# A change to a kernel

A Trainium2 kernel in raw Bass. Each change is traced through the code before it is run; then its result is given, and at the end why.

## The inputs

From the reference program:

~~~python
kernel_name = 'mk_vit_tower_cls_d1_tok_img1024_r4_31c033'
~~~

The reference program's inputs, by name, type and shape:

~~~text
x: float32 [64, 3, 96, 96]
cls_tok: float32 [1, 1, 256]
L0_tok_W: float32 [256, 768]
L0_tok_b: float32 [256]
L0_tok_pos_embd: float32 [1, 36, 256]
L0_attn_Wq: float32 [256, 256]
L0_attn_Wk: float32 [256, 256]
L0_attn_Wv: float32 [256, 256]
L0_attn_Wo: float32 [256, 256]
L0_ffn_gate_w: float32 [16, 256]
L0_ffn_gate_bias: float32 [16]
L0_ffn_w1: float32 [16, 128, 256]
L0_ffn_w2: float32 [16, 256, 128]
L0_ffn_w3: float32 [16, 128, 256]
L0_ffn_ws1: float32 [128, 256]
L0_ffn_ws2: float32 [256, 128]
L0_ffn_ws3: float32 [128, 256]
~~~

## The kernel

This version passes the check below.

~~~python
from contextlib import ExitStack
import numpy as np
import concourse.bass as bass
from concourse import mybir
ALU = mybir.AluOpType
ACT = mybir.ActivationFunctionType
AX = mybir.AxisListType
F32 = mybir.dt.float32
F32R = mybir.dt.float32r
BF16 = mybir.dt.bfloat16
P = 128
B, N, D = 64, 37, 256
HEADS, HD = 16, 16
PC = 6
E, TOPK = 16, 4
GROUPS, TOPG = 4, 2
ITERS = 8
IMGS = B // ITERS
TOK = IMGS * N
TILES = -(-TOK // P)
ROWS = [min(P, TOK - P * t) for t in range(TILES)]
PAIRS = IMGS // 2
HG = 8
NE = E + 1
EPS = 1e-5
NEG = -1e30
SPAN = 64 + N
FILL = {"next": 1, "norm1": 1, "v": 1, "att0a": 1, "att0b": 1, "att1a": 1, "att1b": 1, "att2a": 1, "att2b": 1,
        "att3a": 1, "att3b": 1, "att4a": 1, "att4b": 1, "wo": 1, "norm2": 1, "turn2": 1,
        "route0": 1, "route1": 1, "route2": 1}
assert sum(FILL.values()) == NE + 2
SPLIT = {"turn1": (0, 1, 2), "v": (3,), "att0a": (4,), "att0b": (5,), "att1a": (6,), "att1b": (7, 8), "att2a": (9,),
         "att2b": (10, 11), "att3a": (12,), "att3b": (13, 14), "att4a": (15,), "att4b": (16,)}
assert sum(SPLIT.values(), ()) == tuple(range(NE))
def build(nc, xT, wpT, pos, bias, wqkvo, gateT, gbias, wexp, ident, causal, hmask, vmask, below, out, comb_dram):
    with ExitStack() as ctx:
        def sb(name, shape, dt=F32):
            return ctx.enter_context(nc.sbuf_tensor(name, shape, dt))
        wp_s = sb("wp_s", [P, PC, D])
        tab = sb("tab", [P, TILES, D])
        w_s = sb("w_s", [P, 4, 2, D])
        gate_s = sb("gate_s", [P, 2, E])
        gb_s = sb("gb_s", [P, TILES, E])
        wexp_h = sb("wexp_h", [P, NE, 6, P], F32R)
        wexp_l = sb("wexp_l", [P, NE, 6, P], F32R)
        id_s = sb("id_s", [P, P])
        idb_s = sb("idb_s", [P, SPAN], BF16)
        causal_s = sb("causal_s", [P, HG, N], BF16)
        hmask_s = sb("hmask_s", [P, HG])
        vmask_s = sb("vmask_s", [2 * N, 2])
        below_s = sb("below_s", [P, E, E])
        half_s = sb("half_s", [P, 1])
        eps_s = sb("eps_s", [P, 1])
        shared_s = sb("shared_s", [P, 1])
        x_s = sb("x_s", [P, PC, TOK])
        h_nat = sb("h_nat", [P, TILES, D])
        xn = sb("xn", [P, TILES, D])
        h2 = sb("h2", [P, TILES, D])
        hnT = h2[:].rearrange("p t d -> p (t d)")[:, 0:2 * TOK].rearrange("p (c t) -> p c t", c=2)
        turn = sb("turn", [P, 4 * TOK])
        tT = turn[:, 0:2 * TOK].rearrange("p (c t) -> p c t", c=2)
        v_sb = turn[0:2 * N, 0:PAIRS * D].rearrange("p (m d) -> p m d", d=D)
        st = sb("st", [P, 2, TILES, 6])
        mv = sb("mv", [P, 2, TILES, 2])
        ve = sb("ve", [P, 2, TILES])
        rstd = sb("rstd", [P, 2, TILES])
        qT = sb("qT", [P, 2, IMGS, N])
        kT = sb("kT", [P, 2, IMGS, N])
        oT = qT[:].rearrange("p g m t -> p g (m t)")
        work = sb("work", [P, 4 * HG * N + 2 * HEADS * N])
        bdk = work[:, 0:4 * HG * N].rearrange("p (g m n) -> p g m n", g=2, m=2)
        ex = work[:, 4 * HG * N:].rearrange("p (b h k) -> p b h k", b=2, h=HEADS)
        ecmp = work[:, 0:2 * TILES * E * E].rearrange("p (s t e f) -> p s t e f", s=2, t=TILES, e=E)
        causal_f = work[:, 0:HG * N].rearrange("p (h k) -> p h k", h=HG)
        tmp = sb("tmp", [P, 12 * P])
        th, s1, us, gs = (tmp[:, TOK * n:TOK * n + TOK] for n in range(4))
        bdv = sb("bdv", [2 * N, IMGS, D])
        nmax = sb("nmax", [P, 2, HEADS])
        rsum = sb("rsum", [P, 2, HEADS])
        rinv = sb("rinv", [P, 2, HEADS])
        ptT = sb("ptT", [2 * N, 8, 2, N])
        lg = sb("lg", [P, TILES, E])
        lg1 = sb("lg1", [P, TILES, E])
        sc = sb("sc", [P, TILES, E])
        biased = sb("biased", [P, TILES, E])
        gmax = sb("gmax", [P, TILES, GROUPS])
        gcmp = sb("gcmp", [P, 2, TILES, GROUPS, GROUPS])
        grank = sb("grank", [P, TILES, GROUPS])
        keep = sb("keep", [P, TILES, GROUPS])
        kneg = sb("kneg", [P, TILES, GROUPS])
        sm = sb("sm", [P, TILES, E])
        rank = sb("rank", [P, TILES, E])
        comb = sb("comb", [P, TILES, E])
        combT = sb("combT", [E, TOK])
        x_h = sb("x_h", [P, 2, 2, TOK], F32R)
        x_l = sb("x_l", [P, 2, 2, TOK], F32R)
        h2T = sb("h2T", [P, 2, 2, TOK])
        cb = sb("cb", [P, 2, 2, TOK])
        raw = [a.rearrange("p (c q) -> p c q", c=6) for a in
               (tmp[:, 0:6 * P], tmp[:, 6 * P:12 * P], cb[:].rearrange("p b e t -> p (b e t)")[:, 0:6 * P],
                h2T[:].rearrange("p b c t -> p (b c t)")[:, 0:6 * P])]
        SLOTS = len(raw)
        g_h = sb("g_h", [P, 2, TOK], F32R)
        g_l = sb("g_l", [P, 2, TOK], F32R)
        yo = sb("yo", [P, 2, TOK])
        front = [ctx.enter_context(nc.psum_tensor(f"front{b}", [P, 512], F32)) for b in range(4)]
        ps_h1, ps_h3, ps_y0, ps_y1 = (ctx.enter_context(nc.psum_tensor(n, [P, 512], F32))
                                      for n in ("ps_h1", "ps_h3", "ps_y0", "ps_y1"))
        names = """x_in w_in raw_in0 raw_in1 raw_in2 raw_in3 raw_h raw_l0 raw_l1 tab_sum init
        banks_zero wp_in table_in v_ok v_in patched h_ok h_stat h_agg h_var h_rstd xn_ok xT_ps hnT_ok qk_ps qk_ok v_ps bdv_ok
        bdk0 bdk1 s_ps s_max s_sub s_exp s_sum s_inv s_norm pt_ps pt_ok o_ps o_ok
        wo_ps h2_ok h2_stat h2_agg h2_var h2_rstd x2_ok t2_ps t2_ok xh_ok xl_ok lg_ps lg_exp
        route_step comb_ok ct_ps ct_ok cb_stored cb_in0 cb_in1
        h1_ps h3_ps th_ok s1_ok u_ok y_out g_ok gh_ok gl_ok y_ps yo_ok stored""".split()
        S = {n: ctx.enter_context(nc.semaphore(n)) for n in names}
        block = ctx.enter_context(nc.Block())
        TABLE_LOADS = 3
        CONST_LOADS = 7
        INITS = 6
        ROUTE_STEPS = 18
        PATCH_BANKS = (2, 3, 0)
        def tile(t):
            return slice(P * t, P * t + ROWS[t])
        def parity(buf, i):
            return buf[:, bass.ds(i % 2, 1)].rearrange("p b c t -> p (b c) t")
        def passes(slot):
            before = 0
            for name, n in FILL.items():
                if name == slot:
                    return range(before - 1, before - 1 + n)
                before += n
            return range(0)
        @block.sync
        def _(sp):
            sp.dma_start(wp_s[:], wpT).then_inc(S["wp_in"], 16)
            for dst, src in ((tab[:], pos), (h2[:], bias), (id_s[:], ident)):
                sp.dma_start(dst, src).then_inc(S["table_in"], 16)
            for dst, src in ((w_s[:], wqkvo), (causal_f, causal), (hmask_s[:], hmask), (vmask_s[:], vmask), (gate_s[:], gateT),
                             (gb_s[:], gbias), (below_s[:], below)):
                sp.dma_start(dst, src).then_inc(S["w_in"], 16)
            def load_experts(es):
                for e in es:
                    if e >= SLOTS:
                        sp.wait_ge(S[f"raw_l{e % 2}"], (e - SLOTS) // 2 + 1)
                    sp.dma_start(raw[e % SLOTS], wexp[:, e]).then_inc(S[f"raw_in{e % SLOTS}"], 16)
            def values(i):
                sp.wait_ge(S["v_ok"], (i + 1) * PAIRS)
                for r in range(2):
                    for im in range(2):
                        sp.dma_start(bdv[N * r:N * r + N].rearrange("t (p m) d -> t p m d", m=2)[:, :, im],
                                     v_sb[N * im:N * im + N]).then_inc(S["v_in"], 16)
            def next_images(i):
                sp.wait_ge(S["patched"], (i + 1) * TILES)
                sp.dma_start(x_s[:], xT[bass.ds(i + 1, 1)].rearrange("i p c t -> p (i c) t")) \
                    .then_inc(S["x_in"], 16)
            def weights_rows(i, first):
                sp.wait_ge(S["ct_ok"], i + 1)
                sp.dma_start(comb_dram[bass.ds(i, 1)].rearrange("i e t -> (i e) t"), combT[:]) \
                    .then_inc(S["cb_stored"], 16)
                if not first:
                    sp.wait_ge(S["yo_ok"], i)
                    sp.dma_start(out[:, :, bass.ds((i - 1) * TOK, TOK)], yo[:]).then_inc(S["stored"], 16)
                sp.wait_ge(S["cb_stored"], (i + 1) * 16)
            def spread(i, q, first):
                if q >= 2:
                    sp.wait_ge(S["g_ok"], i * NE + 2 * q - 1)
                elif not first:
                    sp.wait_ge(S["g_ok"], (i - 1) * NE + NE - 2 + 2 * q)
                src = comb_dram[bass.ds(i, 1), 2 * q:2 * q + 2].rearrange("i e t -> i (e t)")
                sp.dma_start(cb[:, q % 2].rearrange("p e t -> p (e t)"), src.to_broadcast([P, 2 * TOK])) \
                    .then_inc(S[f"cb_in{q % 2}"], 16)
            def iteration(i, first, more):
                weights_rows(i, first)
                for q in range(2):
                    spread(i, q, first)
                values(i + 1)
                if more:
                    next_images(i + 1)
                for q in range(2, E // 2):
                    spread(i, q, first)
            sp.sem_inc(S["stored"], 16)
            load_experts(range(SLOTS + 2))
            values(0)
            load_experts(range(SLOTS + 2, NE))
            next_images(0)
            for odd in range(2):
                sp.wait_ge(S[f"raw_l{odd}"], (NE + 1 - odd) // 2)
            iteration(0, True, True)
            with sp.Fori(1, ITERS - 2) as i:
                iteration(i, False, True)
            iteration(ITERS - 2, False, False)
            weights_rows(ITERS - 1, False)
            for q in range(E // 2):
                spread(ITERS - 1, q, False)
            for slot in range(2):
                sp.wait_ge(S[f"cb_in{slot}"], 16 * ITERS * E // 4)
            sp.wait_ge(S["yo_ok"], ITERS)
            sp.dma_start(out[:, :, (ITERS - 1) * TOK:ITERS * TOK], yo[:]).then_inc(S["stored"], 16)
            sp.wait_ge(S["stored"], 16 * (ITERS + 1))
        @block.gpsimd
        def _(pool):
            pool.memset(half_s[:], -0.5).then_inc(S["init"], 1)
            pool.memset(eps_s[:], EPS).then_inc(S["init"], 1)
            pool.memset(shared_s[:], 0.5).then_inc(S["init"], 1)
            pool.wait_ge(S["init"], INITS)
            pool.wait_ge(S["w_in"], 16 * CONST_LOADS)
            def weigh(j, k):
                pool.wait_ge(S["u_ok"], j * NE + k + 1)
                if k >= 1:
                    q = (k - 1) // 2
                    pool.wait_ge(S[f"cb_in{q % 2}"], 16 * (j * (E // 4) + q // 2 + 1))
                if k >= 1:
                    pool.wait_ge(S["gl_ok"], j * NE + k)
                weights = cb[:, (k - 1) // 2 % 2, (k - 1) % 2] if k else shared_s[:].to_broadcast([P, TOK])
                pool.tensor_tensor(gs, us, weights, ALU.mult).then_inc(S["g_ok"], 1)
            def experts(j, slot):
                if j is None:
                    for e in SPLIT.get(slot, ()):
                        if e % 2 == 0:
                            pool.wait_ge(S["raw_h"], e + 1)
                            pool.tensor_tensor(wexp_l[:, e], raw[e % SLOTS], wexp_h[:, e].bitcast(F32),
                                               ALU.subtract).then_inc(S["raw_l0"], 1)
                else:
                    for k in passes(slot):
                        if k + 1 < NE:
                            weigh(j, k + 1)
                    if slot == "route2":
                        pool.wait_ge(S["y_out"], j + 1)
                        pool.tensor_tensor(yo[:], yo[:], parity(h2T, j), ALU.add).then_inc(S["yo_ok"], 1)
            def rstds(i, which, tiles, agg, var, done):
                for t in tiles:
                    r = ROWS[t]
                    pool.wait_ge(S[agg], i * TILES + t + 1)
                    pool.tensor_tensor(ve[0:r, which, t:t + 1], mv[0:r, which, t, 1:2], eps_s[0:r],
                                       ALU.add).then_inc(S[var], 1)
                    pool.wait_ge(S[var], i * TILES + t + 1)
                    pool.tensor_tensor(rstd[0:r, which, t:t + 1], ve[0:r, which, t:t + 1], half_s[0:r],
                                       ALU.pow).then_inc(S[done], 1)
            def iteration(i, j, more):
                for slot in ("norm1", "turn1"):
                    experts(j, slot)
                def heads_apart(p):
                    if p == 0:
                        pool.wait_ge(S["qk_ok"], i * 4 + 4)
                    else:
                        pool.wait_ge(S["s_ps"], i * PAIRS + p)
                    pool.tensor_tensor(
                        bdk[:, 1].rearrange("p m (h k) -> p m h k", h=HG),
                        kT[:, 1, 2 * p:2 * p + 2, None, :].to_broadcast([P, 2, HG, N]),
                        hmask_s[:, None, :, None].to_broadcast([P, 2, HG, N]),
                        ALU.mult).then_inc(S["bdk1"], 1)
                heads_apart(0)
                experts(j, "v")
                for p in range(PAIRS + 1):
                    if p + 1 < PAIRS:
                        heads_apart(p + 1)
                    experts(j, f"att{p}a")
                    if p < PAIRS:
                        pool.wait_ge(S["s_inv"], i * PAIRS + p + 1)
                        pool.tensor_tensor(ex[0:SPAN, p % 2], ex[0:SPAN, p % 2],
                                           rinv[0:SPAN, p % 2, :, None].to_broadcast([SPAN, HEADS, N]),
                                           ALU.mult).then_inc(S["s_norm"], 1)
                    experts(j, f"att{p}b")
                experts(j, "wo")
                rstds(i, 1, range(TILES), "h2_agg", "h2_var", "h2_rstd")
                for slot in ("norm2", "turn2", "route0", "route1"):
                    experts(j, slot)
                if more:
                    rstds(i + 1, 0, range(2), "h_agg", "h_var", "h_rstd")
                experts(j, "route2")
                experts(i, "next")
                if more:
                    rstds(i + 1, 0, range(2, TILES), "h_agg", "h_var", "h_rstd")
            rstds(0, 0, range(TILES), "h_agg", "h_var", "h_rstd")
            iteration(0, None, True)
            with pool.Fori(1, ITERS - 1) as i:
                iteration(i, i - 1, True)
            iteration(ITERS - 1, ITERS - 2, False)
            for slot in list(FILL)[1:]:
                experts(ITERS - 1, slot)
        @block.scalar
        def _(act):
            act.dma_start(x_s[:], xT[0]).then_inc(S["x_in"], 16)
            def experts(j, slot):
                if j is None:
                    for e in SPLIT.get(slot, ()):
                        act.wait_ge(S[f"raw_in{e % SLOTS}"], 16 * (e // SLOTS + 1))
                        act.activation(wexp_h[:, e], raw[e % SLOTS], ACT.Copy).then_inc(S["raw_h"], 1)
                else:
                    for k in passes(slot):
                        if k + 1 < NE:
                            act.wait_ge(S["h1_ps"], j * NE + k + 2)
                            if k >= 0:
                                act.wait_ge(S["s1_ok"], j * NE + k + 1)
                            act.activation(th, ps_h1[:, 0:TOK], ACT.Tanh, scale=0.5).then_inc(S["th_ok"], 1)
                        if 0 <= k < NE:
                            act.wait_ge(S["g_ok"], j * NE + k + 1)
                            if k >= 2:
                                act.wait_ge(S["y_ps"], j * NE + k - 1)
                            act.activation(g_h[:, k % 2], gs, ACT.Copy).then_inc(S["gh_ok"], 1)
                    if slot == "route2":
                        act.wait_ge(S["y_ps"], (j + 1) * NE)
                        act.wait_ge(S["stored"], 16 * (j + 1))
                        act.activation(yo[:, 0], ps_y0[:, 0:TOK], ACT.Copy)
                        act.activation(yo[:, 1], ps_y1[:, 0:TOK], ACT.Copy).then_inc(S["y_out"], 1)
            def iteration(i, j):
                experts(j, "norm1")
                for t in range(TILES):
                    act.wait_ge(S["xT_ps"], i * TILES + t + 1)
                    act.activation(hnT[:, :, tile(t)],
                                   front[2 + t % 2][:, 0:2 * P].rearrange("p (c t) -> p c t", c=2)[:, :, 0:ROWS[t]],
                                   ACT.Copy).then_inc(S["hnT_ok"], 1)
                experts(j, "turn1")
                for n in range(4):
                    g, is_k = divmod(n, 2)
                    act.wait_ge(S["qk_ps"], i * 4 + n + 1)
                    act.activation((kT if is_k else qT)[:, g], front[n][:, 0:TOK].rearrange("p (m t) -> p m t", t=N),
                                   ACT.Copy, scale=1.0 if is_k else HD ** -0.5).then_inc(S["qk_ok"], 1)
                for p in range(PAIRS):
                    act.wait_ge(S["v_ps"], i * PAIRS + p + 1)
                    act.activation(v_sb[:, p], front[p][0:2 * N, 0:D], ACT.Copy).then_inc(S["v_ok"], 1)
                experts(j, "v")
                for p in range(PAIRS + 1):
                    experts(j, f"att{p}a")
                    if p < PAIRS:
                        act.wait_ge(S["s_sub"], i * PAIRS + p + 1)
                        act.activation(ex[0:SPAN, p % 2], ex[0:SPAN, p % 2], ACT.Exp).then_inc(S["s_exp"], 1)
                    if p >= 1:
                        q = p - 1
                        for hf in range(2):
                            act.wait_ge(S["pt_ps"], (i * PAIRS + q) * 2 + hf + 1)
                            act.activation(
                                ptT[:, 4 * hf:4 * hf + 4],
                                front[2 + hf][0:2 * N, :].rearrange("p (c m t) -> p c m t", c=4, m=2)[:, :, :, 0:N],
                                ACT.Copy).then_inc(S["pt_ok"], 1)
                    if p < PAIRS:
                        act.wait_ge(S["v_in"], (i + 1) * 64)
                        for odd in range(2):
                            vals = bdv[:, 2 * p:2 * p + 2].rearrange("t m (g o d) -> t (m g) o d", o=2, d=HD)[:, :, odd]
                            act.activation(vals, vals, ACT.Copy, scale=vmask_s[:, odd:odd + 1]).then_inc(S["bdv_ok"], 1)
                    experts(j, f"att{p}b")
                experts(j, "wo")
                experts(j, "norm2")
                if j is None:
                    act.wait_ge(S["raw_l1"], NE // 2)
                for t in range(TILES):
                    act.wait_ge(S["t2_ps"], i * TILES + t + 1)
                    turned = front[2 + t % 2][:].rearrange("p (c t) -> p c t", c=4)[:, :, 0:ROWS[t]]
                    act.activation(tT[:, :, tile(t)], turned[:, 2:4], ACT.Copy).then_inc(S["t2_ok"], 1)
                    act.activation(parity(h2T, i)[:, :, tile(t)], turned[:, 0:2], ACT.Copy).then_inc(S["t2_ok"], 1)
                act.wait_ge(S["w_in"], 16 * CONST_LOADS)
                act.wait_ge(S["t2_ok"], (i + 1) * TILES * 2)
                act.activation(parity(x_h, i), tT, ACT.Copy).then_inc(S["xh_ok"], 1)
                experts(j, "turn2")
                act.wait_ge(S["lg_ps"], i + 1)
                act.activation(lg[:], front[0][:, 0:TILES * E].rearrange("p (t e) -> p t e", e=E), ACT.Exp,
                               scale=-1.0).then_inc(S["lg_exp"], 1)
                for slot in ("route0", "route1", "route2"):
                    experts(j, slot)
                experts(i, "next")
                act.wait_ge(S["ct_ps"], i + 1)
                act.activation(combT[:], front[1][0:E, 0:TOK], ACT.Copy).then_inc(S["ct_ok"], 1)
            iteration(0, None)
            with act.Fori(1, ITERS) as i:
                iteration(i, i - 1)
            for slot in list(FILL)[1:]:
                experts(ITERS - 1, slot)
        @block.vector
        def _(dve):
            for b in front:
                dve.memset(b[:], 0.0).then_inc(S["banks_zero"], 1)
            dve.memset(xn[:], 0.0).then_inc(S["init"], 1)
            dve.wait_ge(S["table_in"], 16 * TABLE_LOADS)
            dve.tensor_tensor(tab[:], tab[:], h2[:], ALU.add).then_inc(S["tab_sum"], 1)
            dve.wait_ge(S["w_in"], 16 * CONST_LOADS)
            dve.tensor_copy(idb_s[:], id_s[:, 0:SPAN]).then_inc(S["init"], 1)
            dve.tensor_copy(causal_s[:], causal_f).then_inc(S["init"], 1)
            dve.wait_ge(S["tab_sum"], 1)
            def experts(j, slot):
                if j is None:
                    for e in SPLIT.get(slot, ()):
                        if e % 2 == 1:
                            dve.wait_ge(S["raw_h"], e + 1)
                            dve.tensor_tensor(wexp_l[:, e], raw[e % SLOTS], wexp_h[:, e].bitcast(F32),
                                              ALU.subtract).then_inc(S["raw_l1"], 1)
                    return
                for k in passes(slot):
                    if k + 1 < NE:
                        dve.wait_ge(S["th_ok"], j * NE + k + 2)
                        if k >= 0:
                            dve.wait_ge(S["u_ok"], j * NE + k + 1)
                        dve.scalar_tensor_tensor(s1, th, 1.0, ps_h1[:, 0:TOK], ALU.add,
                                                 ALU.mult).then_inc(S["s1_ok"], 1)
                    if 0 <= k < NE:
                        dve.wait_ge(S["gh_ok"], j * NE + k + 1)
                        if k >= 2:
                            dve.wait_ge(S["y_ps"], j * NE + k - 1)
                        dve.tensor_tensor(g_l[:, k % 2], gs, g_h[:, k % 2].bitcast(F32),
                                          ALU.subtract).then_inc(S["gl_ok"], 1)
                    if k + 1 < NE:
                        dve.wait_ge(S["s1_ok"], j * NE + k + 2)
                        dve.wait_ge(S["h3_ps"], j * NE + k + 2)
                        if k >= 0:
                            dve.wait_ge(S["g_ok"], j * NE + k + 1)
                        dve.tensor_tensor(us, s1, ps_h3[:, 0:TOK],
                                          ALU.mult).then_inc(S["u_ok"], 1)
            def norm_stats(i, t, which, bank, ps, other, res, pre):
                r = ROWS[t]
                dve.wait_ge(S[ps], i * TILES + t + 1)
                dve.tensor_tensor(res[0:r, t], front[bank][0:r, 0:D], other[0:r, t],
                                  ALU.add).then_inc(S[pre + "_ok"], 1)
                dve.wait_ge(S[pre + "_ok"], i * TILES + t + 1)
                dve.bn_stats(st[0:r, which, t], res[0:r, t]).then_inc(S[pre + "_stat"], 1)
                dve.wait_ge(S["w_in"], 16 * CONST_LOADS)
                dve.wait_ge(S[pre + "_stat"], i * TILES + t + 1)
                dve.bn_aggr(mv[0:r, which, t], st[0:r, which, t]).then_inc(S[pre + "_agg"], 1)
            def norm_apply(i, which, res, pre, done):
                for t in range(TILES):
                    r = ROWS[t]
                    dve.wait_ge(S[pre + "_agg"], i * TILES + t + 1)
                    dve.wait_ge(S[pre + "_rstd"], i * TILES + t + 1)
                    dve.tensor_scalar(xn[0:r, t], res[0:r, t], mv[0:r, which, t, 0:1],
                                      rstd[0:r, which, t:t + 1], ALU.subtract, ALU.mult).then_inc(S[done], 1)
            def embed_stats(i, t):
                norm_stats(i, t, 0, PATCH_BANKS[t], "patched", tab, h_nat, "h")
            def embed_apply(i):
                norm_apply(i, 0, h_nat, "h", "xn_ok")
            def iteration(i, j, more):
                experts(j, "norm1")
                experts(j, "turn1")
                def heads_apart(p):
                    if p == 0:
                        dve.wait_ge(S["qk_ok"], i * 4 + 4)
                    if p >= 1:
                        dve.wait_ge(S["s_ps"], i * PAIRS + p)
                    dve.tensor_tensor(
                        bdk[:, 0].rearrange("p m (h k) -> p m h k", h=HG),
                        kT[:, 0, 2 * p:2 * p + 2, None, :].to_broadcast([P, 2, HG, N]),
                        hmask_s[:, None, :, None].to_broadcast([P, 2, HG, N]),
                        ALU.mult).then_inc(S["bdk0"], 1)
                heads_apart(0)
                experts(j, "v")
                for p in range(PAIRS + 1):
                    if p < PAIRS:
                        dve.wait_ge(S["s_ps"], i * PAIRS + p + 1)
                        for g in range(2):
                            a = dve.tensor_reduce(nmax[0:SPAN, p % 2, HG * g:HG * g + HG],
                                                  front[g][0:SPAN, 0:HG * N].rearrange("p (h k) -> p h k", h=HG),
                                                  AX.X, ALU.max, negate=True)
                        a.then_inc(S["s_max"], 1)
                        dve.wait_ge(S["s_max"], i * PAIRS + p + 1)
                        if p >= 2:
                            dve.wait_ge(S["pt_ps"], (i * PAIRS + p - 1) * 2)
                        for g in range(2):
                            a = dve.tensor_tensor(
                                ex[0:SPAN, p % 2, HG * g:HG * g + HG],
                                front[g][0:SPAN, 0:HG * N].rearrange("p (h k) -> p h k", h=HG),
                                nmax[0:SPAN, p % 2, HG * g:HG * g + HG, None].to_broadcast([SPAN, HG, N]), ALU.add)
                        a.then_inc(S["s_sub"], 1)
                    experts(j, f"att{p}a")
                    if p + 1 < PAIRS:
                        heads_apart(p + 1)
                    if p < PAIRS:
                        dve.wait_ge(S["s_exp"], i * PAIRS + p + 1)
                        dve.tensor_reduce(rsum[0:SPAN, p % 2], ex[0:SPAN, p % 2], AX.X,
                                          ALU.add).then_inc(S["s_sum"], 1)
                        dve.wait_ge(S["s_sum"], i * PAIRS + p + 1)
                        dve.reciprocal(rinv[0:SPAN, p % 2], rsum[0:SPAN, p % 2]).then_inc(S["s_inv"], 1)
                    experts(j, f"att{p}b")
                    if p >= 1:
                        q = p - 1
                        dve.wait_ge(S["o_ps"], i * PAIRS + q + 1)
                        dve.tensor_copy(oT[:, :, 2 * N * q:2 * N * (q + 1)],
                                        front[2][:, 0:4 * N].rearrange("p (g t) -> p g t", g=2)) \
                            .then_inc(S["o_ok"], 1)
                experts(j, "wo")
                for t in range(TILES):
                    norm_stats(i, t, 1, t % 2, "wo_ps", h_nat, h2, "h2")
                norm_apply(i, 1, h2, "h2", "x2_ok")
                experts(j, "norm2")
                dve.wait_ge(S["w_in"], 16 * CONST_LOADS)
                dve.wait_ge(S["xh_ok"], i + 1)
                dve.tensor_tensor(parity(x_l, i), tT, parity(x_h, i).bitcast(F32),
                                  ALU.subtract).then_inc(S["xl_ok"], 1)
                experts(j, "turn2")
                r = i * ROUTE_STEPS
                dve.wait_ge(S["lg_exp"], i + 1)
                dve.tensor_scalar(lg1[:], lg[:], 1.0, None, ALU.add).then_inc(S["route_step"], 1)
                dve.wait_ge(S["route_step"], r + 1)
                dve.reciprocal(sc[:], lg1[:]).then_inc(S["route_step"], 1)
                dve.wait_ge(S["route_step"], r + 2)
                dve.tensor_tensor(biased[:], sc[:], gb_s[:], ALU.add).then_inc(S["route_step"], 1)
                dve.wait_ge(S["route_step"], r + 3)
                by_group = biased[:].rearrange("p t (g k) -> p (t g) k", g=GROUPS)
                dve.tensor_reduce(gmax[:].rearrange("p t g -> p (t g)"), by_group, AX.X, ALU.max).then_inc(S["route_step"], 1)
                dve.wait_ge(S["route_step"], r + 4)
                mine = gmax[:, :, :, None].to_broadcast([P, TILES, GROUPS, GROUPS])
                other = gmax[:, :, None, :].to_broadcast([P, TILES, GROUPS, GROUPS])
                lower = below_s[:, None, 0:GROUPS, 0:GROUPS].to_broadcast([P, TILES, GROUPS, GROUPS])
                dve.tensor_tensor(gcmp[:, 0], other, mine, ALU.is_gt)
                dve.tensor_tensor(gcmp[:, 1], other, mine, ALU.is_equal).then_inc(S["route_step"], 1)
                dve.wait_ge(S["route_step"], r + 5)
                dve.tensor_tensor(gcmp[:, 1], gcmp[:, 1], lower, ALU.mult).then_inc(S["route_step"], 1)
                dve.wait_ge(S["route_step"], r + 6)
                dve.tensor_tensor(gcmp[:, 0], gcmp[:, 0], gcmp[:, 1], ALU.add).then_inc(S["route_step"], 1)
                dve.wait_ge(S["route_step"], r + 7)
                dve.tensor_reduce(grank[:], gcmp[:, 0], AX.X, ALU.add).then_inc(S["route_step"], 1)
                dve.wait_ge(S["route_step"], r + 8)
                if j is not None and more:
                    embed_stats(i + 1, 0)
                experts(j, "route0")
                dve.tensor_scalar(keep[:], grank[:], float(TOPG), None, ALU.is_lt).then_inc(S["route_step"], 1)
                dve.wait_ge(S["route_step"], r + 9)
                dve.tensor_scalar(kneg[:], keep[:], -1.0, -NEG, ALU.add, ALU.mult).then_inc(S["route_step"], 1)
                dve.wait_ge(S["route_step"], r + 10)
                masked = sm[:].rearrange("p t (g k) -> p (t g) k", g=GROUPS)
                shape = [P, TILES * GROUPS, E // GROUPS]
                dve.tensor_tensor(masked, by_group,
                                  keep[:].rearrange("p t g -> p (t g)")[:, :, None].to_broadcast(shape), ALU.mult).then_inc(S["route_step"], 1)
                dve.wait_ge(S["route_step"], r + 11)
                dve.tensor_tensor(masked, masked,
                                  kneg[:].rearrange("p t g -> p (t g)")[:, :, None].to_broadcast(shape), ALU.add).then_inc(S["route_step"], 1)
                dve.wait_ge(S["route_step"], r + 12)
                experts(j, "route1")
                mine = sm[:, :, :, None].to_broadcast([P, TILES, E, E])
                other = sm[:, :, None, :].to_broadcast([P, TILES, E, E])
                lower = below_s[:, None, 0:E, 0:E].to_broadcast([P, TILES, E, E])
                dve.tensor_tensor(ecmp[:, 0], other, mine, ALU.is_gt)
                dve.tensor_tensor(ecmp[:, 1], other, mine, ALU.is_equal).then_inc(S["route_step"], 1)
                dve.wait_ge(S["route_step"], r + 13)
                dve.tensor_tensor(ecmp[:, 1], ecmp[:, 1], lower, ALU.mult).then_inc(S["route_step"], 1)
                dve.wait_ge(S["route_step"], r + 14)
                if j is None:
                    embed_stats(i + 1, 0)
                if more:
                    embed_stats(i + 1, 1)
                dve.tensor_tensor(ecmp[:, 0], ecmp[:, 0], ecmp[:, 1], ALU.add).then_inc(S["route_step"], 1)
                dve.wait_ge(S["route_step"], r + 15)
                dve.tensor_reduce(rank[:], ecmp[:, 0], AX.X, ALU.add).then_inc(S["route_step"], 1)
                dve.wait_ge(S["route_step"], r + 16)
                dve.tensor_scalar(rank[:], rank[:], float(TOPK), 0.5, ALU.is_lt, ALU.mult).then_inc(S["route_step"], 1)
                dve.wait_ge(S["route_step"], r + 17)
                dve.tensor_tensor(comb[:], rank[:], sc[:], ALU.mult).then_inc(S["route_step"], 1)
                experts(j, "route2")
                experts(i, "next")
                if more:
                    embed_stats(i + 1, 2)
                    embed_apply(i + 1)
            for t in range(TILES):
                embed_stats(0, t)
            embed_apply(0)
            iteration(0, None, True)
            with dve.Fori(1, ITERS - 1) as i:
                iteration(i, i - 1, True)
            iteration(ITERS - 1, ITERS - 2, False)
            for slot in list(FILL)[1:]:
                experts(ITERS - 1, slot)
        @block.tensor
        def _(pe):
            def patch(t):
                for c in range(PC):
                    m = pe.matmul(front[PATCH_BANKS[t]][0:ROWS[t], 0:D], x_s[:, c, tile(t)], wp_s[:, c],
                                  start=(c == 0), stop=(c == PC - 1))
                m.then_inc(S["patched"], 1)
            pe.wait_ge(S["banks_zero"], len(front))
            pe.wait_ge(S["x_in"], 16)
            pe.wait_ge(S["wp_in"], 16)
            for t in range(TILES):
                patch(t)
            pe.wait_ge(S["w_in"], 16 * CONST_LOADS)
            pe.wait_ge(S["init"], INITS)
            def split_product(o, stat_h, stat_l, mov_h, mov_l, first, last):
                pe.matmul(o, stat_h, mov_h, start=first, stop=False)
                pe.matmul(o, stat_h, mov_l, start=False, stop=False)
                return pe.matmul(o, stat_l, mov_h, start=False, stop=last)
            def up(j, k):
                for w, o in ((0, ps_h1), (1, ps_h3)):
                    if k >= 1 and w == 0:
                        pe.wait_ge(S["s1_ok"], j * NE + k)
                    if k >= 1 and w == 1:
                        pe.wait_ge(S["u_ok"], j * NE + k)
                    for d in range(2):
                        c = 2 * w + d
                        m = split_product(o[:, 0:TOK], wexp_h[:, k, c], wexp_l[:, k, c],
                                          parity(x_h, j)[:, d], parity(x_l, j)[:, d], d == 0, d == 1)
                    m.then_inc(S["h3_ps" if w else "h1_ps"], 1)
            def down(j, k):
                pe.wait_ge(S["gl_ok"], j * NE + k + 1)
                for d, o in ((0, ps_y0), (1, ps_y1)):
                    m = split_product(o[:, 0:TOK], wexp_h[:, k, 4 + d], wexp_l[:, k, 4 + d],
                                      g_h[:, k % 2], g_l[:, k % 2], k == 0, k == NE - 1)
                m.then_inc(S["y_ps"], 1)
            def experts(j, slot):
                if j is None:
                    return
                for k in passes(slot):
                    if k == -1:
                        pe.wait_ge(S["xl_ok"], j + 1)
                    if k + 1 < NE:
                        up(j, k + 1)
                    if 1 <= k <= NE:
                        down(j, k - 1)
            def iteration(i, j, more):
                experts(j, "norm1")
                for t in range(TILES):
                    pe.wait_ge(S["xn_ok"], i * TILES + t + 1)
                    if t >= 2:
                        pe.wait_ge(S["hnT_ok"], i * TILES + t - 1)
                    for c in range(2):
                        m = pe.transpose(front[2 + t % 2][:, P * c:P * c + P], xn[:, t, P * c:P * c + P], id_s[:])
                    m.then_inc(S["xT_ps"], 1)
                experts(j, "turn1")
                pe.wait_ge(S["hnT_ok"], (i + 1) * TILES)
                for n in range(4):
                    g, is_k = divmod(n, 2)
                    if n == 1 and j is not None:
                        pe.wait_ge(S["ct_ok"], i)
                    for c in range(2):
                        m = pe.matmul(front[n][:, 0:TOK], w_s[:, is_k, c, P * g:P * g + P], hnT[:, c],
                                      start=(c == 0), stop=(c == 1))
                    m.then_inc(S["qk_ps"], 1)
                for p in range(PAIRS):
                    pe.wait_ge(S["qk_ok"], i * 4 + p + 1)
                    for c in range(2):
                        m = pe.matmul(front[p][0:2 * N, 0:D], hnT[:, c, 2 * N * p:2 * N * (p + 1)], w_s[:, 2, c],
                                      start=(c == 0), stop=(c == 1))
                    m.then_inc(S["v_ps"], 1)
                experts(j, "v")
                for p in range(PAIRS + 1):
                    if p < PAIRS:
                        pe.wait_ge(S["bdk0"], i * PAIRS + p + 1)
                        pe.wait_ge(S["bdk1"], i * PAIRS + p + 1)
                        if p == 0:
                            pe.wait_ge(S["v_ok"], (i + 1) * PAIRS)
                        else:
                            pe.wait_ge(S["s_sub"], i * PAIRS + p)
                        for g in range(2):
                            pe.matmul(front[g][0:SPAN, 0:HG * N], idb_s[:], causal_s[:].rearrange("k h q -> k (h q)"),
                                      start=True, stop=False)
                            for im in range(2):
                                m = pe.matmul(front[g][64 * im:64 * im + N, 0:HG * N], qT[:, g, 2 * p + im],
                                              bdk[:, g, im], start=False, stop=True)
                        m.then_inc(S["s_ps"], 1)
                    experts(j, f"att{p}a")
                    if p >= 1:
                        q = p - 1
                        pe.wait_ge(S["s_norm"], i * PAIRS + q + 1)
                        if q >= 1:
                            pe.wait_ge(S["o_ok"], i * PAIRS + q)
                        for hf in range(2):
                            for c in range(4):
                                h = 8 * hf + 2 * c
                                m = pe.transpose(front[2 + hf][0:2 * N, P * c:P * c + SPAN],
                                                 ex[0:SPAN, q % 2, h:h + 2].rearrange("p h k -> p (h k)"),
                                                 id_s[0:SPAN, 0:SPAN])
                            m.then_inc(S["pt_ps"], 1)
                    experts(j, f"att{p}b")
                    if p >= 1:
                        pe.wait_ge(S["bdv_ok"], (i * PAIRS + q + 1) * 2)
                        for hf in range(2):
                            pe.wait_ge(S["pt_ok"], (i * PAIRS + q) * 2 + hf + 1)
                            for im in range(2):
                                for c in range(4):
                                    col = 2 * N * hf + N * im
                                    m = pe.matmul(front[2][32 * c:32 * c + 32, col:col + N],
                                                  bdv[:, 2 * q + im, P * hf + 32 * c:P * hf + 32 * c + 32],
                                                  ptT[:, 4 * hf + c, im], start=True, stop=True)
                        m.then_inc(S["o_ps"], 1)
                experts(j, "wo")
                pe.wait_ge(S["o_ok"], (i + 1) * PAIRS)
                for t in range(TILES):
                    if t >= 2:
                        pe.wait_ge(S["h2_ok"], i * TILES + t - 1)
                    for c in range(2):
                        m = pe.matmul(front[t % 2][0:ROWS[t], 0:D], oT[:, c, tile(t)], w_s[:, 3, c],
                                      start=(c == 0), stop=(c == 1))
                    m.then_inc(S["wo_ps"], 1)
                experts(j, "norm2")
                for t in range(TILES):
                    pe.wait_ge(S["x2_ok"], i * TILES + t + 1)
                    if t >= 2:
                        pe.wait_ge(S["t2_ok"], (i * TILES + t - 1) * 2)
                    for c in range(4):
                        src = h2 if c < 2 else xn
                        m = pe.transpose(front[2 + t % 2][:, P * c:P * c + P], src[:, t, P * (c % 2):P * (c % 2) + P],
                                         id_s[:])
                    m.then_inc(S["t2_ps"], 1)
                experts(j, "turn2")
                pe.wait_ge(S["t2_ok"], (i + 1) * TILES * 2)
                for t in range(TILES):
                    for c in range(2):
                        m = pe.matmul(front[0][0:ROWS[t], E * t:E * t + E], tT[:, c, tile(t)], gate_s[:, c],
                                      start=(c == 0), stop=(c == 1))
                m.then_inc(S["lg_ps"], 1)
                if more:
                    pe.wait_ge(S["x_in"], (i + 2) * 16)
                    patch(0)
                experts(j, "route0")
                if more:
                    patch(1)
                experts(j, "route1")
                if more:
                    pe.wait_ge(S["lg_exp"], i + 1)
                    patch(2)
                experts(j, "route2")
                experts(i, "next")
                pe.wait_ge(S["route_step"], (i + 1) * ROUTE_STEPS)
                for t in range(TILES):
                    m = pe.transpose(front[1][0:E, tile(t)], comb[0:ROWS[t], t], id_s[0:ROWS[t], 0:ROWS[t]])
                m.then_inc(S["ct_ps"], 1)
            iteration(0, None, True)
            with pe.Fori(1, ITERS - 1) as i:
                iteration(i, i - 1, True)
            iteration(ITERS - 1, ITERS - 2, False)
            for slot in list(FILL)[1:]:
                experts(ITERS - 1, slot)
def _lay_out(inp):
    def rows(a):
        return np.ascontiguousarray(a.reshape(-1, P, a.shape[-1]).transpose(1, 0, 2))
    def tiled(a):
        full = np.zeros((TILES * P, a.shape[-1]), a.dtype)
        full[:TOK] = a
        return np.ascontiguousarray(full.reshape(TILES, P, -1).transpose(1, 0, 2))
    x = inp["x"]
    G = x.shape[-1] // 16
    patches = x.reshape(B, 3, G, 16, G, 16).transpose(1, 3, 5, 0, 2, 4).reshape(PC * P, B, G * G)
    xT = np.zeros((PC * P, B, N), x.dtype)
    xT[:, :, 1:] = patches
    xT = xT.reshape(PC, P, ITERS, TOK).transpose(2, 1, 0, 3)
    pos = np.concatenate([inp["cls_tok"][0], inp["L0_tok_pos_embd"][0]])
    bias = np.zeros((N, D), x.dtype)
    bias[1:] = inp["L0_tok_b"]
    wqkvo = np.stack([rows(inp["L0_attn_" + n]) for n in ("Wq", "Wk", "Wv", "Wo")], axis=1)
    w1 = np.concatenate([inp["L0_ffn_ws1"][None], inp["L0_ffn_w1"]])
    w3 = np.concatenate([inp["L0_ffn_ws3"][None], inp["L0_ffn_w3"]])
    w2 = np.concatenate([inp["L0_ffn_ws2"][None], inp["L0_ffn_w2"]])
    up = np.stack([w1, w3], axis=1).reshape(NE, 2, P, 2, P).transpose(4, 0, 1, 3, 2).reshape(P, NE, 4, P)
    down = w2.transpose(2, 0, 1).reshape(P, NE, 2, P)
    ch = np.arange(D)
    causal = np.zeros((P, N))
    causal[:N] = causal[64:SPAN] = np.where(np.arange(N)[None, :] > np.arange(N)[:, None], NEG, 0.0)
    return {
        "xT": xT, "wpT": rows(inp["L0_tok_W"].T), "pos": tiled(np.tile(pos, (IMGS, 1))),
        "bias": tiled(np.tile(bias, (IMGS, 1))), "wqkvo": wqkvo, "gateT": rows(inp["L0_ffn_gate_w"].T),
        "gbias": np.broadcast_to(inp["L0_ffn_gate_bias"], (P, TILES, E)), "wexp": np.concatenate([up, down], axis=2),
        "ident": np.eye(P, dtype=np.float32),
        "causal": np.repeat(causal[:, None], HG, axis=1).astype(np.float32),
        "hmask": (np.arange(P)[:, None] // HD == np.arange(HG)).astype(np.float32),
        "vmask": (np.arange(2 * N)[:, None] // N == np.arange(2)).astype(np.float32),
        "below": np.broadcast_to(np.tri(E, k=-1, dtype=np.float32), (P, E, E)),
    }
def kernel(**inputs):
    import concourse.bacc as _bacc
    from concourse.bass_utils import run_bass_kernel_spmd as _run
    nc = _bacc.Bacc("TRN2", target_bir_lowering=False, num_devices=1)
    laid = _lay_out({k: np.asarray(v) for k, v in inputs.items()})
    arrays, args = {}, []
    for name, a in laid.items():
        a = np.ascontiguousarray(a)
        arrays[f"in_{name}_dram"] = a
        args.append(nc.dram_tensor(f"in_{name}_dram", a.shape, mybir.dt.from_np(a.dtype), kind="ExternalInput").ap())
    args.append(nc.dram_tensor("out_dram", (P, 2, B * N), F32, kind="ExternalOutput").ap())
    args.append(nc.dram_tensor("token_weights", (ITERS, E, TOK), F32, kind="Internal").ap())
    build(nc, *args)
    r = _run(nc, [arrays], core_ids=[0])
    got = r.results[0]["out_dram"]
    return np.ascontiguousarray(got.transpose(2, 1, 0)).reshape(B, N, D)
~~~

## The check

Each version is built for the chip and then run in the instruction-level simulator with its race detector on. The run must end, and the outputs must be finite and agree with the reference within bounds. A version can fail by a data race, a semaphore race, a deadlock, NaN or inf, wrong values, a read of memory that it has not written, or a refusal by the build. The simulator fills memory that was never written with NaN and refuses most reads of bytes that still belong to an earlier tile. The race detector takes semaphore waits and drains, with what follows from them, as order. Queue order serves between TensorE's matmuls and transposes, except in the row-tile case below; on another engine it does not order a compute instruction's write after an earlier compute instruction's read, whatever the distance. It also counts as data races, when nothing orders them, two engines on one PSUM bank and 32-partition quadrant, reads included; two matmuls from different row tiles of one tiling mode into one bank and quadrant; and two Pool instructions in which different Q7 cores both read or both write the same 16 partitions, the cores being counted from each operand's start partition. A wait on an engine's compute instruction covers its earlier compute instructions. Most reads of SBUF or PSUM bytes last written under another tensor's name are refused, padding included.

## Change 1, to the kernel above

~~~diff
--- before.py
+++ after.py
@@ -29,8 +29,7 @@
         "att3a": 1, "att3b": 1, "att4a": 1, "att4b": 1, "wo": 1, "norm2": 1, "turn2": 1,
         "route0": 1, "route1": 1, "route2": 1}
 assert sum(FILL.values()) == NE + 2
-SPLIT = {"turn1": (0, 1, 2), "v": (3,), "att0a": (4,), "att0b": (5,), "att1a": (6,), "att1b": (7, 8), "att2a": (9,),
-         "att2b": (10, 11), "att3a": (12,), "att3b": (13, 14), "att4a": (15,), "att4b": (16,)}
+SPLIT = {'turn1': (0, 1, 2), 'v': (3,), 'att0b': (4,), 'att1b': (5, 6), 'att2b': (7,), 'att3b': (8, 9), 'att4b': (10, 11), 'norm2': (12,), 'turn2': (13,), 'route0': (14, 15), 'route1': (16,)}
 assert sum(SPLIT.values(), ()) == tuple(range(NE))
 def build(nc, xT, wpT, pos, bias, wqkvo, gateT, gbias, wexp, ident, causal, hmask, vmask, below, out, comb_dram):
     with ExitStack() as ctx:
@@ -97,8 +96,7 @@
         h2T = sb("h2T", [P, 2, 2, TOK])
         cb = sb("cb", [P, 2, 2, TOK])
         raw = [a.rearrange("p (c q) -> p c q", c=6) for a in
-               (tmp[:, 0:6 * P], tmp[:, 6 * P:12 * P], cb[:].rearrange("p b e t -> p (b e t)")[:, 0:6 * P],
-                h2T[:].rearrange("p b c t -> p (b c t)")[:, 0:6 * P])]
+               (tmp[:, 0:6 * P], tmp[:, 6 * P:12 * P], cb[:].rearrange("p b e t -> p (b e t)")[:, 0:6 * P])]
         SLOTS = len(raw)
         g_h = sb("g_h", [P, 2, TOK], F32R)
         g_l = sb("g_l", [P, 2, TOK], F32R)
@@ -106,7 +104,7 @@
         front = [ctx.enter_context(nc.psum_tensor(f"front{b}", [P, 512], F32)) for b in range(4)]
         ps_h1, ps_h3, ps_y0, ps_y1 = (ctx.enter_context(nc.psum_tensor(n, [P, 512], F32))
                                       for n in ("ps_h1", "ps_h3", "ps_y0", "ps_y1"))
-        names = """x_in w_in raw_in0 raw_in1 raw_in2 raw_in3 raw_h raw_l0 raw_l1 tab_sum init
+        names = """x_in w_in raw_in0 raw_in1 raw_in2 raw_h raw_l tab_sum init
         banks_zero wp_in table_in v_ok v_in patched h_ok h_stat h_agg h_var h_rstd xn_ok xT_ps hnT_ok qk_ps qk_ok v_ps bdv_ok
         bdk0 bdk1 s_ps s_max s_sub s_exp s_sum s_inv s_norm pt_ps pt_ok o_ps o_ok
         wo_ps h2_ok h2_stat h2_agg h2_var h2_rstd x2_ok t2_ps t2_ok xh_ok xl_ok lg_ps lg_exp
@@ -141,7 +139,7 @@
             def load_experts(es):
                 for e in es:
                     if e >= SLOTS:
-                        sp.wait_ge(S[f"raw_l{e % 2}"], (e - SLOTS) // 2 + 1)
+                        sp.wait_ge(S["raw_l"], e - SLOTS + 1)
                     sp.dma_start(raw[e % SLOTS], wexp[:, e]).then_inc(S[f"raw_in{e % SLOTS}"], 16)
             def values(i):
                 sp.wait_ge(S["v_ok"], (i + 1) * PAIRS)
@@ -181,10 +179,10 @@
             sp.sem_inc(S["stored"], 16)
             load_experts(range(SLOTS + 2))
             values(0)
-            load_experts(range(SLOTS + 2, NE))
+            load_experts(range(SLOTS + 2, 2 * SLOTS))
             next_images(0)
-            for odd in range(2):
-                sp.wait_ge(S[f"raw_l{odd}"], (NE + 1 - odd) // 2)
+            load_experts(range(2 * SLOTS, NE))
+            sp.wait_ge(S["raw_l"], NE)
             iteration(0, True, True)
             with sp.Fori(1, ITERS - 2) as i:
                 iteration(i, False, True)
@@ -216,10 +214,9 @@
             def experts(j, slot):
                 if j is None:
                     for e in SPLIT.get(slot, ()):
-                        if e % 2 == 0:
-                            pool.wait_ge(S["raw_h"], e + 1)
-                            pool.tensor_tensor(wexp_l[:, e], raw[e % SLOTS], wexp_h[:, e].bitcast(F32),
-                                               ALU.subtract).then_inc(S["raw_l0"], 1)
+                        pool.wait_ge(S["raw_h"], e + 1)
+                        pool.tensor_tensor(wexp_l[:, e], raw[e % SLOTS], wexp_h[:, e].bitcast(F32),
+                                           ALU.subtract).then_inc(S["raw_l"], 1)
                 else:
                     for k in passes(slot):
                         if k + 1 < NE:
@@ -341,8 +338,6 @@
                     experts(j, f"att{p}b")
                 experts(j, "wo")
                 experts(j, "norm2")
-                if j is None:
-                    act.wait_ge(S["raw_l1"], NE // 2)
                 for t in range(TILES):
                     act.wait_ge(S["t2_ps"], i * TILES + t + 1)
                     turned = front[2 + t % 2][:].rearrange("p (c t) -> p c t", c=4)[:, :, 0:ROWS[t]]
@@ -357,6 +352,8 @@
                                scale=-1.0).then_inc(S["lg_exp"], 1)
                 for slot in ("route0", "route1", "route2"):
                     experts(j, slot)
+                if j is None:
+                    act.wait_ge(S["raw_l"], NE)
                 experts(i, "next")
                 act.wait_ge(S["ct_ps"], i + 1)
                 act.activation(combT[:], front[1][0:E, 0:TOK], ACT.Copy).then_inc(S["ct_ok"], 1)
@@ -378,11 +375,6 @@
             dve.wait_ge(S["tab_sum"], 1)
             def experts(j, slot):
                 if j is None:
-                    for e in SPLIT.get(slot, ()):
-                        if e % 2 == 1:
-                            dve.wait_ge(S["raw_h"], e + 1)
-                            dve.tensor_tensor(wexp_l[:, e], raw[e % SLOTS], wexp_h[:, e].bitcast(F32),
-                                              ALU.subtract).then_inc(S["raw_l1"], 1)
                     return
                 for k in passes(slot):
                     if k + 1 < NE:
~~~

### Trace

Step 1. The hunks, in order.
- SPLIT: new slot map. Expert 3 in v, 4 in att0b, 5-6 att1b, 7 att2b, 8-9 att3b, 10-11 att4b, 12 norm2, 13 turn2, 14-15 route0, 16 route1.
- raw: three slots (two halves of `tmp`, then `cb`); `h2T` is dropped.
- names: raw_in3, raw_l0 and raw_l1 go, raw_l comes.
- load_experts: the wait becomes `raw_l >= e - SLOTS + 1`.
- SP tail: loads 5, then next_images(0), then loads 6..16, then raw_l >= 17.
- Pool: all 17 subtractions, each incrementing raw_l.
- ACT: the raw_l1 wait before the t2 copies goes; a raw_l >= 17 wait comes before `experts(i, "next")`.
- DVE: its odd subtractions and their raw_h waits go.

Step 2. Names and coverage. The assert on SPLIT wants 0..16 in order: 0,1,2 | 3 | 4 | 5,6 | 7 | 8,9 | 10,11 | 12 | 13 | 14,15 | 16, which holds. ACT and Pool both call `experts(j, slot)` for every one of these slots, in the same order. No printed line still uses raw_in3, raw_l0 or raw_l1. The odd subtraction on Pool has the same SBUF operands and dtypes as the even one, so no PSUM operand reaches Pool.

Step 3. Slot reuse. e=3 overwrites slot 0 after raw_l >= 1. Pool's increment for e=0 follows its read, and that instruction waited `raw_h >= 1`, so the ACT read is also covered. A middle trip, e=10, takes slot 1 after raw_l >= 8, meaning e=7 is finished, which is the slot's last user. e=16 takes slot 1 after raw_l >= 14, e=13 finished. ACT waits `16 * (e // SLOTS + 1)`: e=3 wants raw_in0 >= 32, e=16 wants raw_in1 >= 96 (loads 1,4,7,10,13,16, six loads). Each slot has one DMA in flight, because the preceding load was consumed before the next is issued. raw_l is incremented by Pool alone, so no mixture of increments meets a wait.

Step 4. Can the loads deadlock? SP issues 0..2, then 3 and 4 after raw_l 1 and 2, both from Pool's turn1. ACT's turn1 needs only loads 0..2. values(0) wants v_ok 4; ACT makes the V copies before its "v" slot, and those need PE only. ACT at p=0 waits v_in 64, and SP has nothing left before values(0) except loads 3 and 4. Load 5 wants raw_l 3. next_images(0) wants patched 3, met before iteration 0. Load 6 wants raw_l 4 (e=3, slot v), and ACT uses it in att1b.

Step 5. The later loads. Load 7 wants raw_l 5 (e=4, att0b); 8 and 9 want 6 and 7 (att1b), used in att3b; 10 and 11 want 8 and 9 (e=7 att2b, e=8 att3b), used in att4b. Load 12 wants 10 (e=9, att3b), used in norm2. Load 13 wants 11 (e=10, att4b), used in turn2. Loads 14 and 15 want 12 and 13 (att4b, norm2), used in route0. Load 16 wants 14 (turn2), used in route1. Every need lies in an earlier slot. For pairs inside a slot, such as 8,9 or 14,15, the wait never names the same slot's own expert. No cycle there.

Step 6. Do the new Pool slots block another chain? Pool's norm2 comes after the h2 rstds, so DVE's x2_ok does not depend on it. ACT's norm2 conversion of e=12 needs Pool only up to e=9. Pool's route1 precedes `rstds(i + 1, 0, range(2), ...)` and needs ACT's e=16, which follows lg_ps; PE reaches lg_ps from t2_ok. ACT then waits raw_l 17, which Pool reaches without anything from ACT beyond raw_h 17. SP's raw_l 17 wait precedes weights_rows(0), which wants ct_ok 1, later in ACT. PE's x_in 32 was issued before load 6. The chain finishes.

Step 7. Does PE read weights before they exist? Previously xl_ok carried all of wexp; now experts 12..16 may be late. up(0,0) waits xl_ok 1 and reads expert 0. Its wexp_h is earlier ACT work than xh_ok. Its wexp_l is Pool work before the h2_rstd increments, which DVE waited on before x2_ok and xl_ok. up(0,1) begins with `s1_ok >= 1`; s1 waited th_ok 1, and ACT issued th only after raw_l >= 17. So experts 1..16, high and low, are behind that chain. down(0,0) follows gl_ok 1, later still.

Step 8. `tmp` as th, s1, us, gs (columns 0:296, 296:592, 592:888, 888:1184). The first th write overlaps slot 0, last read for e=15; raw_l 17 includes raw_h 17, so both the ACT and Pool reads are past. s1 and us on DVE wait th_ok 1. us and gs overlap slot 1, read for e=16; Pool's gs write waits u_ok 1, which returns through th_ok to raw_l 17. Pool's own write after its read is therefore semaphore-ordered and does not rest on queue order.

Step 9. `cb` as slot 2: last load e=14. spread(0,0) is issued after SP's raw_l 17 wait, so it follows all reads of it. `h2T` is written by ACT with no raw tenant left; that is what the removed raw_l1 wait protected. Its tile writes cover 128+128+40 = 296 columns, all that Pool later reads.

Step 10. Did DVE's removed raw_h waits order something else in iteration 0? rsum at p=2 follows s_exp, which follows DVE's own s_sub, after the p=0 reciprocal. rinv at p=2 follows pt_ps for p=0, hence s_norm, Pool's read. nmax at p=2 follows s_ps 3, which waited s_sub 2. bdk0 rewrites wait s_ps. The oT copy waits o_ps, after the score matmuls that read those qT images. Front banks: DVE reads bank 2 only after o_ps, which waited ACT's pt_ok; banks 0 and 1 at p=0 come after v_ok through PE. h2 over hnT waits wo_ps, behind PE's QKV reads. Each is ordered by its own wait.

Step 11. Did ACT's removed wait order tT? tT overlays v_sb, and ACT waited v_in 64, so the value DMAs are complete. x_s reload follows patched 3; its new place in SP order still has that wait. No Pool instruction was moved to another start partition: the subtractions span all 128 partitions from 0, and the neighbouring ones start at 0 as well, so each core keeps its own 16.

Step 12. Weighing. The riskiest access is PE's read of the late wexp_l 12..16, closed by `act.wait_ge(S["raw_l"], NE)` before th and by `s1_ok` in up(0,1). Next is the load cascade on three slots, which is free of cycles by steps 4 to 6. Arithmetic is the same subtraction on a different engine, so values should hold. The forecast is a pass.

Verdict before the run: it passes the check (chance of passing: 93 in 100).

### Result

The version passed the check.

## Why change 1 passed

A near version failed with a data race:

~~~text
RaceCondition: Single-core race (core 0)
WRITE(tmp) without proper synchronization with prior op READ(tmp) which is Pool instruction #44, but this WRITE is only synchronized with Pool instructions through #42.
Prior Instruction I-364 :  PL TensorTensor wait:S[raw_h]>=16 out=[dt.float32r@wexp_l_set+11520:[[13056, 128], [1, 768]]] in=[dt.float32@tmp_set:[[1536, 128], [1, 768]], dt.float32@wexp_h_set+11520:[[13056, 128], [1, 768]]] op=AluOpType.subtract  update:S[raw_l]++1
Current Instruction I-864 : ACT Activation wait:S[h1_ps]>=1 out=[dt.float32@tmp_set:[[1536, 128], [1, 296]]] in=[dt.float32@ps_h1_set:[[512, 128], [1, 296]], 0, 0.5, 0] func=ActivationFunctionType.Tanh  update:S[th_ok]++1
~~~

From that version to this one:

~~~diff
--- before.py
+++ after.py
@@ -353,4 +353,6 @@
                 for slot in ("route0", "route1", "route2"):
                     experts(j, slot)
+                if j is None:
+                    act.wait_ge(S["raw_l"], NE)
                 experts(i, "next")
                 act.wait_ge(S["ct_ps"], i + 1)
~~~

The weakest place is the first write of `th`. `th` is `tmp` columns 0:296, inside raw slot 0 (0:768). With three slots, the last tenant of slot 0 is expert 15, which Pool now subtracts in `route0`, after all of its rstd work for this iteration's second norm.

ACT starts tanh for expert 0 in `experts(i, "next")`. Its `h1_ps` wait leads back through PE to `xl_ok`, not to Pool's late subtractions. Only `act.wait_ge(S["raw_l"], NE)` puts all 17 of them before that write.

The near version lacks this wait. Its message names Pool's subtraction with `wait:S[raw_h]>=16` (expert 15, `tmp` read) against ACT's Tanh with `wait:S[h1_ps]>=1`. Ordering reached only Pool #42. That fits expert 13, since ACT needed load 16, which waits `raw_l >= 14`.

The rule is in the check's text and the message: a write needs a semaphore path from an earlier read on another engine.

In the kernel before the change, expert 16 (slot 0) was subtracted in `att4b`, before Pool's `h2_rstd` increments, and `act.wait_ge(S["raw_l1"], NE // 2)` covered DVE's odd experts, 13 in slot 1 included.

The same wait also covers PE: `up(0, 1)` needs `s1_ok`, which needs `th_ok`.

The trace in hindsight. The forecast was right. Step 8 decided it: it names expert 15 as the last reader of slot 0 under `th` and closes the write with raw_l 17, the very pair in the near version's message. Step 7 follows the same wait to PE's late weight reads. The recounted load thresholds (raw_l 5 for load 7, 14 for load 16), raw_in1 at 96 and the 296 columns all agree with the code. 

The pass settles steps 4 to 6 (no deadlock in the three-slot cascade) and step 10 (DVE's removed `raw_h` waits ordered nothing that was still needed), as far as the simulator goes. A chip run was not run.

To carry over. When staging buffers share memory with later scratch and their last consumer is moved later or to another engine, recompute which item is the last tenant of each slot and check that the scratch's first writer waits for that item's reader.
